# Second layer-norm statistics of the first twelve token tiles moved from bn_stats/bn_aggr on VectorE to accumulator outputs on VectorE and ScalarE, with later window gathers and TensorE warm-up matmuls

A Trainium2 kernel in raw Bass, reviewed for correctness before it was run.

## The reference

~~~python
import numpy as np
import jax
import jax.numpy as jnp
def _softmax(x, axis=-1):
    return jax.nn.softmax(x, axis=axis)
def _gelu(x):
    return jax.nn.gelu(x, approximate=True)
def _silu(x):
    return jax.nn.silu(x)
def _sigmoid(x):
    return jax.nn.sigmoid(x)
def _layernorm(x, axis=-1, eps=1e-05):
    m = jnp.mean(x, axis=axis, keepdims=True)
    v = jnp.var(x, axis=axis, keepdims=True)
    return (x - m) / jnp.sqrt(v + eps)
def _scatter_add(tgt, idx, src, axis=0):
    return tgt.at[idx].add(src)
def _segment_sum(src, seg, n):
    return jax.ops.segment_sum(src, seg, n)
kernel_name = 'mk_flamingo_gated_d1_seqx_r4_b667d5'
def setup_inputs(seed: int=0):
    np.random.seed(seed)
    _w = jnp.asarray
    def _rec_inputs():
        import jax
        import jax.numpy as jnp
        _rk = jax.random.key(seed)
        x = -0.0003929 + 0.9999 * jax.random.normal(jax.random.fold_in(_rk, 1), (4, 512, 256), jnp.float32)
        _lenS = 512 - jax.random.randint(jax.random.fold_in(_rk, 7), (4,), 0, max(1, 512 // 4) + 1, jnp.int32)
        _lenS2 = 1601 - jax.random.randint(jax.random.fold_in(_rk, 8), (4,), 0, max(1, 1601 // 4) + 1, jnp.int32)
        _ctx_1024P = jax.random.normal(jax.random.fold_in(_rk, 11), (4, 16, 256), jnp.float32)
        _ctx_1024c = jax.random.dirichlet(jax.random.fold_in(_rk, 511), 0.3 * jnp.ones((16,), jnp.float32), (4, 1601))
        _ctx_1024t = jnp.einsum('bsk,bkd->bsd', _ctx_1024c, _ctx_1024P)
        _ctx_1024t = _ctx_1024t * jax.lax.rsqrt(jnp.mean(jnp.square(_ctx_1024t)) + 1e-12) * 0.953939
        ctx_1024 = -0.000514642 + 1.00011 * (_ctx_1024t + 0.3 * jax.random.normal(jax.random.fold_in(_rk, 611), (4, 1601, 256), jnp.float32))
        itok_BxS_0_511 = jax.random.randint(jax.random.fold_in(_rk, 12), (4, 512), 0, 128, jnp.int32)
        _g = jax.random.normal(jax.random.fold_in(_rk, 9001), (2, 1), jnp.float32)
        _g = jnp.sign(_g) * jnp.maximum(jnp.abs(_g), 1.0) + (_g == 0) * 1.0
        g_xattn = _g[0]
        g_ffn = _g[1]
        return (x, ctx_1024, itok_BxS_0_511, g_xattn, g_ffn)
    x, ctx_1024, itok_BxS_0_511, g_xattn, g_ffn = _rec_inputs()
    def _L0_xattn_setup():
        import jax, jax.numpy as jnp
        import numpy as np
        Q_DIM = 256
        KV_DIM = 256
        D_ATTN = 256
        N_HEADS = 16
        HDIM = D_ATTN // N_HEADS
        LOOKBACK = 3
        KW = LOOKBACK + 1
        SCALE = HDIM ** (-0.5)
        B, LQ, LKV = (4, 1024, 128)
        def _split_heads(x):
            b, l, _ = x.shape
            return x.reshape(b, l, N_HEADS, HDIM).transpose(0, 2, 1, 3)
        key = jax.random.key(seed)
        ks = jax.random.split(key, 6)
        q = jax.random.normal(ks[0], (B, LQ, Q_DIM), dtype=jnp.float32)
        kv_src = jax.random.normal(ks[1], (B, LKV, KV_DIM), dtype=jnp.float32)
        seg_id = jnp.sort(jax.random.randint(ks[2], (B, LQ), 0, LKV), axis=-1)
        Wq = jax.random.normal(ks[3], (D_ATTN, Q_DIM), dtype=jnp.float32) * Q_DIM ** (-0.5)
        Wkv = jax.random.normal(ks[4], (2 * D_ATTN, KV_DIM), dtype=jnp.float32) * KV_DIM ** (-0.5)
        Wo = jax.random.normal(ks[5], (Q_DIM, D_ATTN), dtype=jnp.float32) * D_ATTN ** (-0.5)
        return {'q': q, 'kv_src': kv_src, 'seg_id': seg_id, 'Wq': Wq, 'Wkv': Wkv, 'Wo': Wo}
    _L0_xattn_all = _L0_xattn_setup()
    _L0_xattn_in = {k: v for k, v in _L0_xattn_all.items() if k in ('Wq', 'Wkv', 'Wo')}
    del _L0_xattn_all
    def _L0_ffn_setup():
        import jax, jax.numpy as jnp
        import numpy as np
        TOP_K = 2
        key = jax.random.key(seed)
        ks = jax.random.split(key, 6)
        B, S, H, F, E = (4, 512, 256, 1024, 8)
        scale = 0.02
        x = jax.random.normal(ks[0], (B, S, H), dtype=jnp.float32)
        gate_w = jax.random.normal(ks[1], (E, H), dtype=jnp.float32) * scale
        w1 = jax.random.normal(ks[2], (E, H, F), dtype=jnp.float32) * scale
        b1 = jnp.zeros((E, F), dtype=jnp.float32)
        w2 = jax.random.normal(ks[3], (E, F, H), dtype=jnp.float32) * scale
        b2 = jnp.zeros((E, H), dtype=jnp.float32)
        return {'x': x, 'gate_w': gate_w, 'w1': w1, 'b1': b1, 'w2': w2, 'b2': b2}
    _L0_ffn_all = _L0_ffn_setup()
    _L0_ffn_in = {k: v for k, v in _L0_ffn_all.items() if k in ('gate_w', 'w1', 'b1', 'w2', 'b2')}
    del _L0_ffn_all
    return {'x': x, 'ctx_1024': ctx_1024, 'itok_BxS_0_511': itok_BxS_0_511, 'g_xattn': g_xattn, 'g_ffn': g_ffn, 'L0_xattn_Wq': _L0_xattn_in['Wq'], 'L0_xattn_Wkv': _L0_xattn_in['Wkv'], 'L0_xattn_Wo': _L0_xattn_in['Wo'], 'L0_ffn_gate_w': _L0_ffn_in['gate_w'], 'L0_ffn_w1': _L0_ffn_in['w1'], 'L0_ffn_b1': _L0_ffn_in['b1'], 'L0_ffn_w2': _L0_ffn_in['w2'], 'L0_ffn_b2': _L0_ffn_in['b2']}
def reference(x, ctx_1024, itok_BxS_0_511, g_xattn, g_ffn, L0_xattn_Wq, L0_xattn_Wkv, L0_xattn_Wo, L0_ffn_gate_w, L0_ffn_w1, L0_ffn_b1, L0_ffn_w2, L0_ffn_b2):
    import jax
    import jax.numpy as jnp
    def _L0_xattn_ref(q, kv_src, seg_id, Wq, Wkv, Wo):
        import jax, jax.numpy as jnp
        import numpy as np
        Q_DIM = 256
        KV_DIM = 256
        D_ATTN = 256
        N_HEADS = 16
        HDIM = D_ATTN // N_HEADS
        LOOKBACK = 3
        KW = LOOKBACK + 1
        SCALE = HDIM ** (-0.5)
        B, LQ, LKV = (4, 1024, 128)
        def _split_heads(x):
            b, l, _ = x.shape
            return x.reshape(b, l, N_HEADS, HDIM).transpose(0, 2, 1, 3)
        b, lq, _ = q.shape
        lkv = kv_src.shape[1]
        qh = _split_heads(q @ Wq.T)
        kv = kv_src @ Wkv.T
        k, v = jnp.split(kv, 2, axis=-1)
        kh = _split_heads(k)
        vh = _split_heads(v)
        offsets = jnp.arange(KW)
        gather = seg_id[:, :, None] - offsets
        neg_mask = gather < 0
        gc = jnp.clip(gather, 0, lkv - 1)
        b_idx = jnp.arange(b)[:, None, None]
        k_sel = kh[b_idx, :, gc].transpose(0, 3, 1, 2, 4)
        v_sel = vh[b_idx, :, gc].transpose(0, 3, 1, 2, 4)
        scores = jnp.einsum('bhqd,bhqkd->bhqk', qh, k_sel) * SCALE
        neg_inf = jnp.finfo(scores.dtype).min
        scores = jnp.where(neg_mask[:, None, :, :], neg_inf, scores)
        probs = jax.nn.softmax(scores, axis=-1)
        out = jnp.einsum('bhqk,bhqkd->bhqd', probs, v_sel)
        out = out.transpose(0, 2, 1, 3).reshape(b, lq, D_ATTN)
        return out @ Wo.T
    def _L0_ffn_ref(x, gate_w, w1, b1, w2, b2):
        import jax, jax.numpy as jnp
        import numpy as np
        TOP_K = 2
        E = gate_w.shape[0]
        gate_logits = jnp.einsum('bsh,eh->bse', x, gate_w)
        gate_probs = jax.nn.softmax(gate_logits, axis=-1)
        top_v, top_i = jax.lax.top_k(gate_probs, TOP_K)
        onehot = jax.nn.one_hot(top_i, E, dtype=x.dtype)
        comb_w = jnp.einsum('bsk,bske->bse', top_v, onehot)
        out = jnp.zeros_like(x)
        for e in range(E):
            h = jax.nn.silu(jnp.einsum('bsh,hf->bsf', x, w1[e]) + b1[e])
            y = jnp.einsum('bsf,fh->bsh', h, w2[e]) + b2[e]
            out = out + y * comb_w[..., e:e + 1]
        return out
    x = x + jnp.tanh(g_xattn[0]) * _L0_xattn_ref(_layernorm(x, axis=-1), ctx_1024, itok_BxS_0_511, L0_xattn_Wq, L0_xattn_Wkv, L0_xattn_Wo)
    x = x + jnp.tanh(g_ffn[0]) * _L0_ffn_ref(_layernorm(x, axis=-1), L0_ffn_gate_w, L0_ffn_w1, L0_ffn_b1, L0_ffn_w2, L0_ffn_b2)
    return x
_drawn_inputs = setup_inputs
def setup_inputs(seed=0):
    import zlib
    import numpy as np
    out = dict(_drawn_inputs(seed))
    spreads = {'L0_ffn_b1': (0.0, 0.8), 'L0_ffn_b2': (0.0, 0.381)}
    factors = {}
    for name, (base, spread) in spreads.items():
        noise = np.random.default_rng([zlib.crc32(name.encode()), seed]).standard_normal(out[name].shape)
        drawn = base * np.exp(spread * noise) if base else spread * noise
        out[name] = jnp.asarray(drawn.astype(out[name].dtype))
    for name, factor in factors.items():
        out[name] = (out[name] * factor).astype(out[name].dtype)
    return out
~~~

## The kernel before

This version passed the check below.

Parts that the change does not touch are left out, as marked.

~~~python
from contextlib import ExitStack, nullcontext
import concourse.bass as bass
from concourse import mybir
P = 128
F32 = mybir.dt.float32
F16 = mybir.dt.float16
BF16 = mybir.dt.bfloat16
I32 = mybir.dt.int32
U8 = mybir.dt.uint8
U32 = mybir.dt.uint32
ALU = mybir.AluOpType
ACT = mybir.ActivationFunctionType
AX_X = mybir.AxisListType.X
HEADS, WIN, TOP_K = 16, 4, 2
EPS = 1e-5
MASKED = -3.0e38
X_SCALE, W_SCALE, H_SCALE = 64.0, 64.0, 4.0
W_UNSCALE = 1.0 / (H_SCALE * W_SCALE) / W_SCALE
def flamingo_layer(nc, x, ctx_in, seg, g_xattn, g_ffn, Wq, Wkv, Wo, gate_w, w1, b1, w2, b2, out):
    B, S, D = x.shape
    CTX = ctx_in.shape[1]
    E, _, F = w1.shape
    T = B * S // P
    TPB = S // P
    HD = D // HEADS
    KC = D // P
    FC = F // P
    NT = T * TOP_K + E - 1
    FULL = T * TOP_K
    N_TOK = B * S
    CHUNKS = CTX // P
    CTX_ROWS = CTX + WIN - 1
    SLOTS, HOME = 8, 4
    LATE = T - 4
    UNITS = 4 * E
    UC = KC * F // 2
    assert TPB == 4 and KC == 2 and FC == 8 and T == 16 and UNITS == 2 * T and D == 256
    XD = D + E
    b2_split = nc.dram_tensor("b2_split", (2, E, D), F16).ap()
    xd = nc.dram_tensor("tokens_split", (N_TOK, XD), F32).ap()
    kv_near = [nc.dram_tensor(f"near_rows_{b}", (P, 2 * D), F32).ap() for b in range(B)]
    kv_all = nc.dram_tensor("all_rows", (B * CTX_ROWS, 2 * D), F32).ap()
# ... lines 43 to 51 left out
    with ExitStack() as ctx:
        def sb(name, shape, dt):
            return ctx.enter_context(nc.sbuf_tensor(name, shape, dt))
        def sem(name):
            return ctx.enter_context(nc.semaphore(name))
# ... lines 57 to 59 left out
        WT = sb("WT", [P, 2, KC, D], F32)
# ... lines 61 to 202 left out
        ps = ctx.enter_context(nc.psum_tensor("ps", [P, 8, 512], F32))
# ... lines 204 to 217 left out
        ps_from = ps[:, 7, 256:512]
        ps_prev = ps[:, 7, 128:256]
        ps_list = ps[:, 7, :]
        ps_tile = ps[:, 3, :]
        kv_bank = [ps[:, i, :] for i in (4, 5, 6, 7)]
        ps_x16 = ps[:, 0, :].bitcast(F16)
        ps_h = [ps[:, 1:3, :].rearrange("p a c -> p (a c)"), ps[:, 3:5, :].rearrange("p a c -> p (a c)")]
        ps_y = [ps[:, 5, :], ps[:, 6, :]]
        names = """unused x_in0 x_in1 x_in2 x_in3 seg_in wkv_in ctx_in0 ctx_in1 wraw_in small_in w_in0 w_in1 consts cast_consts
            seg_f seg_top_ok seg_top_ps segt_ps segt_ok seg_max_ok seg_flag win_ok
            wkvT_ps wkvT_ok0 wkvT_ok1 ctxT_ps ctxT_ok0 ctxT_ok1 kv_ps kv_ok0 kv_ok1 kv_out0 kv_out1 kv_out2 kv_out3
            wT_ps wT_ok small_ps small_T gates_t b2_in b2_hi_ok b2_lo_ok b2_rows_in b2_split_out
            g_ctx g_ctxT_ps g_ctxT g_kv_ps g_kv g_stored
            stats1 aggr1 var1 rstd1_ok shift1_ok xn_ok xnT_ps xnT_ok q_ps sel_in0 sel_in1 sel_in2 sel_in3 sel_in4 sel_in5 sel_in6 sel_in7
            kprod scored masked topped shifted exped summed inverted prob_ok v_ok v_ok_dve aT_ps aT_ok o_ps
            x1_ok stats2 aggr2 var2_ok rstd2_ok shift2_ok x2_ok x2hi_ok xsplit_ok xd_out0 xd_out1 xd_out2 x2T_ps x2T_ok logit_ps logit_ok
            w_hi_ok w_lo_ok out_in
            rt rt_exp rt_ps b2_zeroed row_ps row_ok pad_hot_ok pad_ps pad_ok span_ps span_ok from_ps from_ok prev_ok tables list_ps tile_ps tile_ok prev_ps comb_in
            slot_w_ok gathered0 gathered1 gathered2 gathered3 xT_ps xT_ok h_ps silu_ok hhi_ok hlo_ok y_half y_ps y_low_ok y_ok scattered out_done""".split()
        s = {n: sem(n) for n in names}
        block = ctx.enter_context(nc.Block())
        def wait(eng, name, value):
            if not isinstance(value, int) or value > 0:
                eng.wait_ge(s[name], value)
        def slot(u):
            c = u % SLOTS
            if c < HOME:
                return sel[:, c, :, :]
            spot = 16 + 2 * (c - HOME)
            return w_parts[:, spot:spot + 2, :, :].rearrange("p u a c -> p (u a c)").bitcast(F32)\
                .rearrange("p (j c) -> p j c", j=WIN)
# ... lines 249 to 255 left out
        def logits_at(u):
            return ps_logit[:, 0:E] if u < LATE else ps_late[1][:, 0:E]
        def norm_call(u):
            return u // 2 if u < LATE else u - LATE // 2
        def tile_count(eng):
# ... lines 261 to 289 left out
        def _(sp):
# ... lines 291 to 295 left out
            def tokens_in(b):
                sp.dma_start(xs[:, TPB * b:TPB * b + TPB, :], x_v[:, TPB * b:TPB * b + TPB, :]).then_inc(s[f"x_in{b}"], 16)
            tokens_in(1)
            def chunk(n, done, src, dst):
                sp.dma_start(ctx_g, ctx_rows[bass.ds(src, P), :]).then_inc(s["g_ctx"], 16)
                sp.wait_ge(s["g_kv"], n + 1)
                sp.dma_start(kv_all[bass.ds(dst, P), :], kv_g).then_inc(s["g_stored"], 16)
                wait(sp, "g_stored", done * 16 + 16)
                sp.sem_inc(s["unused"], 1)
            general = flag(sp)
            with sp.If(general > 0):
                with sp.Fori(0, B) as b:
# ... lines 308 to 311 left out
                    for i in range(WIN - 1):
                        sp.dma_start(kv_all[bass.ds(b * CTX_ROWS + (CTX + i), 1), :], kv_g[P - 1:P, :])\
                            .then_inc(s["g_stored"], 16)
                    wait(sp, "g_stored", b * (16 * (CHUNKS + WIN)) + 16 * (CHUNKS + WIN))
                    sp.sem_inc(s["unused"], 1)
            for b in range(B):
# ... lines 318 to 325 left out
            def step(t):
# ... lines 327 to 338 left out
                if added:
                    sp.wait_ge(s["x1_ok"], t - 1)
                    sp.dma_start(out_v[t - 2], xs[:, t - 2, :]).then_inc(s["out_in"], 16)
                if t == 13:
                    for b in range(B):
# ... lines 344 to 361 left out
            tiles = tile_count(sp)
            wait(sp, "scattered", tiles * 16)
            sp.sem_inc(s["unused"], 1)
        @block.gpsimd
        def _(pool):
            pool.memset(ident[:, :], 0.0).then_inc(s["consts"], 1)
            pool.memset(not_ahead[:, :], 0.0).then_inc(s["consts"], 1)
            pool.memset(ones16[:, :], 1.0).then_inc(s["consts"], 1)
            pool.memset(half[:, :], -0.5).then_inc(s["consts"], 1)
            pool.memset(sixteen[:, :], 16.0).then_inc(s["consts"], 1)
# ... lines 372 to 384 left out
            pool.affine_select(out=far_ahead[:, :], in_=far_ahead[:, :], compare_op=ALU.not_equal, fill=4096.0, base=0,
                               pattern=[[-1, P]], channel_multiplier=1).then_inc(s["consts"], 1)
            def first_norms(n, some):
                pool.wait_ge(s["aggr1"], some.stop)
                pool.tensor_scalar(rstd1[:, some], mv1[:, some, 1], EPS, None, ALU.add).then_inc(s["var1"], 1)
                pool.wait_ge(s["var1"], 2 * n - 1)
                pool.tensor_tensor(rstd1[:, some], rstd1[:, some], half[:, some], ALU.pow).then_inc(s["rstd1_ok"], 1)
                pool.wait_ge(s["rstd1_ok"], n)
                pool.tensor_tensor(shift1[:, some], mv1[:, some, 0], rstd1[:, some], ALU.mult).then_inc(s["var1"], 1)
                pool.wait_ge(s["var1"], 2 * n)
                pool.tensor_scalar(shift1[:, some], shift1[:, some], -1.0, None, ALU.mult).then_inc(s["shift1_ok"], 1)
            first_norms(1, slice(0, TPB))
            pool.wait_ge(s["win_ok"], 1)
            general = flag(pool)
            with pool.If(general > 0):
                pool.wait_ge(s["g_stored"], 16 * B * (CHUNKS + WIN))
            def values(u):
                pool.wait_ge(s["prob_ok"], u + 1)
                v = slot(u)[:, :, D:2 * D].rearrange("p j (h d) -> p j h d", d=HD)
                pr = prob[:, u % 2, :, :].rearrange("p j (h o) -> p j h o", o=1).to_broadcast([P, WIN, HEADS, HD])
                pool.tensor_tensor(v, v, pr, ALU.mult).then_inc(s["v_ok"], 1)
            def norms(u, n):
                some, i = slice(u % 4, u % 4 + n), norm_call(u)
                pool.wait_ge(s["aggr2"], u + n)
                wait(pool, "x2_ok", u + n - 4)
                pool.tensor_scalar(var2[:, 0:n], mv2[:, some, 1], EPS, X_SCALE ** -2, ALU.add, ALU.mult)\
                    .then_inc(s["var2_ok"], 1)
                pool.wait_ge(s["var2_ok"], i + 1)
                pool.tensor_tensor(rstd2[:, some], var2[:, 0:n], half[:, 0:n], ALU.pow).then_inc(s["rstd2_ok"], 1)
                pool.wait_ge(s["rstd2_ok"], i + 1)
                for c in range(some.start, some.stop):
                    last = pool.tensor_scalar(shift2[:, c:c + 1], mv2[:, c:c + 1, 0], rstd2[:, c:c + 1], -1.0, ALU.mult,
                                              ALU.mult)
                last.then_inc(s["shift2_ok"], 1)
            def gather(u):
                if u % TPB == 0:
                    pool.wait_ge(s[f"kv_out{u // TPB}"], 16)
                wait(pool, "aT_ps", u - SLOTS + 1)
                window = slot(u).rearrange("p j c -> p (j c)")
                with pool.If(general < 1):
                    pool.indirect_dma_start(window, None, kv_near[u // TPB],
                                            bass.IndirectOffsetOnAxis(win_near[:, u:u + 1], 0))\
                        .then_inc(s[f"sel_in{u % SLOTS}"], 16)
                with pool.Else():
                    pool.indirect_dma_start(window, None, kv_all,
                                            bass.IndirectOffsetOnAxis(win_all[:, u:u + 1], 0))\
                        .then_inc(s[f"sel_in{u % SLOTS}"], 16)
            def remainder(u):
                n, m = u % 2, u % 3
                pool.wait_ge(s["x2hi_ok"], u + 1)
                pool.tensor_tensor(xsplit[:, m, D:2 * D], x2[:, n, :], xsplit[:, m, 0:D], ALU.subtract)\
                    .then_inc(s["xsplit_ok"], 1)
            for u in range(HOME):
                gather(u)
            first_norms(2, slice(TPB, T))
            pool.wait_ge(s["b2_hi_ok"], 1)
            pool.tensor_scalar(b2_raw[:, :], b2_raw[:, :], 16.0, None, ALU.mult).then_inc(s["b2_lo_ok"], 1)
            pool.wait_ge(s["b2_lo_ok"], 1)
            pool.tensor_tensor(b2_lo[:, :], b2_raw[:, :], b2_hi[:, :], ALU.subtract).then_inc(s["b2_lo_ok"], 1)
            for t in range(T - 1):
                if t >= 1:
                    values(t - 1)
                if t >= 4 and t % 2 == 0:
                    norms(t - 4, 2)
                if t + 4 < T:
                    gather(t + 4)
                if 4 <= t < T - 2:
                    remainder(t - 4)
            values(T - 2)
            remainder(T - 6)
            norms(T - 4, 1)
            remainder(T - 5)
            norms(T - 3, 1)
            remainder(T - 4)
            norms(T - 2, 1)
            remainder(T - 3)
            norms(T - 1, 1)
            remainder(T - 2)
            remainder(T - 1)
            pool.wait_ge(s["o_ps"], T)
            pool.memset(b2_wide, 0.0).then_inc(s["b2_zeroed"], 1)
# ... lines 466 to 470 left out
            def moe(q, k, live):
# ... lines 472 to 480 left out
                if live(4):
                    with filled(pool, tiles[0] if tiles else None, q + 4):
                        wait(pool, "slot_w_ok", q + 1)
                        pool.indirect_dma_start(xg[k], None, xd, bass.IndirectOffsetOnAxis(slot_row[:, at(q + 4)], 0))\
                            .then_inc(s[f"gathered{k}"], 16)
                if live(-1):
                    if q == 1:
                        pool.wait_ge(s["out_in"], 16 * T)
                    with filled(pool, tiles[0] if tiles else None, q - 1):
                        wait(pool, "scattered", q * 16 - 16)
                        pool.wait_ge(s["y_ok"], q)
                        pool.indirect_dma_start(out_rows, bass.IndirectOffsetOnAxis(slot_row[:, at(q - 1)], 0),
                                                y_sb[(k + 3) % 4], None, compute_op=ALU.add).then_inc(s["scattered"], 16)
            expert_steps(moe, 4, 1)
            wait(pool, "scattered", tiles[0] * 16)
            pool.sem_inc(s["unused"], 1)
        @block.scalar
        def _(act):
            act.dma_start(ctx0[:, 0, :], ctx_first[:, 0, :]).then_inc(s["ctx_in0"], 16)
            act.dma_start(xs[:, 0:TPB, :], x_v[:, 0:TPB, :]).then_inc(s["x_in0"], 16)
            act.dma_start(gates[:, 0:1], g_xattn.rearrange("(o n) -> o n", o=1).to_broadcast([P, 1]))\
                .then_inc(s["small_in"], 16)
# ... lines 503 to 523 left out
            def first_x(u):
                act.wait_ge(s["shift1_ok"], 1 if u < TPB else 2)
                wait(act, "xnT_ps", u - 1)
                act.activation(xn[:, u % 2, :], xs[:, u, :], ACT.Identity, scale=rstd1[:, u:u + 1],
                               bias=shift1[:, u:u + 1]).then_inc(s["xn_ok"], 1)
            def first_turned(u):
                act.wait_ge(s["xnT_ps"], u + 1)
                wait(act, "q_ps", u)
                act.activation(xnT[:, :, :].rearrange("p k c -> p (k c)"), ps_t[:, 0:256], ACT.Copy)\
                    .then_inc(s["xnT_ok"], 1)
            def exponentials(t):
                act.wait_ge(s["shifted"], t + 1)
                act.activation(weight[t % 2].rearrange("p j h -> p (j h)"),
                               score[t % 2].rearrange("p j h -> p (j h)"), ACT.Exp,
                               scale=float(HD) ** -0.5).then_inc(s["exped"], 1)
            def attended(u):
                act.wait_ge(s["aT_ps"], u + 1)
                wait(act, "o_ps", u)
                act.activation(aT[:, :, :].rearrange("p k c -> p (k c)"), ps_a[:, 0:256], ACT.Copy)\
                    .then_inc(s["aT_ok"], 1)
            def second_x(u):
                n, c = u % 2, u % 4
                act.wait_ge(s["shift2_ok"], norm_call(u) + 1)
                wait(act, "x2T_ps", u - 1)
                wait(act, "xsplit_ok", u - 1)
                act.activation(x2[:, n, :], xs[:, u, :], ACT.Identity, scale=rstd2[:, c:c + 1],
                               bias=shift2[:, c:c + 1]).then_inc(s["x2_ok"], 1)
            def first_half(u):
                act.wait_ge(s["x2_ok"], u + 1)
                wait(act, f"xd_out{u % 3}", 16 * (u // 3))
                act.activation(xsplit[:, u % 3, 0:D], x2[:, u % 2, :], ACT.Copy).then_inc(s["x2hi_ok"], 1)
            def token_out(u):
                act.wait_ge(s["xsplit_ok"], u + 1)
                act.dma_start(xd_v[u][:, 0:D], xsplit[:, u % 3, :].bitcast(F32)).then_inc(s[f"xd_out{u % 3}"], 16)
            def second_turned(u):
                act.wait_ge(s["x2T_ps"], u + 1)
                wait(act, "logit_ps", u)
                act.activation(x2T[:, :, :].rearrange("p k c -> p (k c)"), turned_at(u), ACT.Copy).then_inc(s["x2T_ok"], 1)
            def logits_kept(u):
                act.wait_ge(s["logit_ps"], u + 1)
                act.activation(logit[:, u, :], logits_at(u), ACT.Copy, scale=1.0 / X_SCALE).then_inc(s["logit_ok"], 1)
            first_x(0)
            act.wait_ge(s["wT_ps"], 1)
# ... lines 567 to 573 left out
            first_x(2)
            first_turned(1)
            act.wait_ge(s["kv_ps"], 4)
            act.activation(kv_sb[:, 3, :], kv_bank[3], ACT.Copy).then_inc(s["kv_ok0"], 1)
            act.wait_ge(s["small_ps"], 1)
            act.activation(gateT[:, :, :].rearrange("p k c -> p (k c)"), ps[:, 3, 0:KC * E], ACT.Copy)\
                .then_inc(s["small_T"], 1)
            act.activation(b1T[:, :], ps[:, 3, 64:64 + E * FC], ACT.Copy).then_inc(s["small_T"], 1)
            act.wait_ge(s["small_in"], 64)
            act.activation(tanh_g[:, :], gates[:, :], ACT.Tanh).then_inc(s["gates_t"], 1)
            act.wait_ge(s["b2_in"], 16)
            act.activation(b2_hi[:, :], b2_raw[:, :], ACT.Copy, scale=16.0).then_inc(s["b2_hi_ok"], 1)
            for t in range(T - 1):
                if t >= 5:
                    token_out(t - 5)
                if t + 3 < T:
                    first_x(t + 3)
                exponentials(t)
                if t >= 4:
                    second_x(t - 4)
                    first_half(t - 4)
                if t >= 1:
                    attended(t - 1)
                if t + 2 < T:
                    first_turned(t + 2)
                if t >= 5:
                    logits_kept(t - 5)
                if t >= 4:
                    second_turned(t - 4)
            logits_kept(T - 6)
            exponentials(T - 1)
# ... lines 605 to 618 left out
            act.wait_ge(s["rt"], RT_SHIFT)
            act.activation(r_ex[:, 0:LATE, :], r_tmp[:, 0:LATE, :], ACT.Exp).then_inc(s["rt_exp"], 1)
            logits_kept(T - 4)
            second_x(T - 2)
# ... lines 623 to 632 left out
            act.wait_ge(s["rt"], RT_SHIFT_LATE)
            act.activation(r_ex[:, LATE:T, :], r_tmp[:, LATE:T, :], ACT.Exp).then_inc(s["rt_exp"], 1)
            for u in (T - 2, T - 1):
                token_out(u)
            act.activation(var2[:, 0:1], half[:, 0:1], ACT.Silu).then_inc(s["unused"], 1)
            act.wait_ge(s["rt"], RT_COMB)
            act.dma_start(xd.rearrange("(t p) d -> p t d", p=P)[:, :, D:XD], r_comb[:, :, :]).then_inc(s["comb_in"], 16)
# ... lines 640 to 655 left out
            def split_weights(u):
                raw, to = unit_places(act, places, u)
                wait(act, "w_lo_ok", u - 1)
                act.activation(part(to, 0), place(raw), ACT.Copy, scale=W_SCALE).then_inc(s["w_hi_ok"], 1)
            act.wait_ge(s["rt"], RT_ORDER)
            for k in range(2):
# ... lines 662 to 664 left out
            def moe(q, k, live):
                if live(0):
                    n = k % 2
                    with filled(act, tiles, q):
                        e = act.value_load(tile_e[0:1, at(q)], min_val=0, max_val=E - 1)
                        biases = b1T[:, bass.ds(e * FC, FC)]
                        for c in range(FC):
                            if c % 4 == 0:
                                act.wait_ge(s["h_ps"], q * 2 + (c // 4 + 1))
                                wait(act, "hlo_ok", q * 2 - 4 + (c // 4 + 1))
                            act.activation(h32[n][:, c * P:c * P + P], ps_h[n][:, c * P:c * P + P], ACT.Silu,
                                           bias=biases[:, c:c + 1], scale=1.0 / (X_SCALE * W_SCALE))\
# ... lines 677 to 679 left out
                if q == 0:
                    act.wait_ge(s["from_ps"], 1)
                    act.activation(e_from[:, :], ps_from[0:E, 0:1], ACT.Copy).then_inc(s["from_ok"], 1)
                    act.wait_ge(s["from_ok"], 1)
                    act.activation(e_prev[:, :], ones16[0:E, :], ACT.Copy, scale=e_from[:, 0:1]).then_inc(s["prev_ok"], 1)
            act.wait_ge(s["rt"], RT_LIST)
            tiles = tile_count(act)
            expert_steps(moe, 2, 0)
        @block.tensor
        def _(pe):
# ... lines 690 to 693 left out
            pe.transpose(ps[0:1, 6, 0:T], seg_top[:, :], ident[0:T, 0:T]).then_inc(s["seg_top_ps"], 1)
            def context_turn(b, bank, first):
                for c in range(KC):
                    mm = pe.transpose(ps[:, bank, first + c * P:first + c * P + P], ctx0[:, b, c * P:c * P + P], ident[:, :])
# ... lines 698 to 737 left out
            def query(u):
                if u == 0:
                    pe.wait_ge(s["wT_ok"], 1)
                pe.wait_ge(s["xnT_ok"], u + 1)
                wait(pe, "kprod", u - 1)
                for c in range(KC):
                    mm = pe.matmul(ps_q[u % 2][:, 0:D], xnT[:, c, :], WqT[:, c, :], start=(c == 0), stop=(c == KC - 1))
                mm.then_inc(s["q_ps"], 1)
            def first_turn(u):
                pe.wait_ge(s["xn_ok"], u + 1)
                wait(pe, "xnT_ok", u)
                for c in range(KC):
                    mm = pe.transpose(ps_t[:, c * P:c * P + P], xn[:, u % 2, c * P:c * P + P], ident[:, :])
                mm.then_inc(s["xnT_ps"], 1)
            def values(u):
                wait(pe, "aT_ok", u)
                for c in range(KC):
                    if u < T - 1:
# ... lines 756 to 762 left out
            def outputs(u):
                pe.wait_ge(s["aT_ok"], u + 1)
                wait(pe, "x1_ok", u)
                for c in range(KC):
                    mm = pe.matmul(ps_o[:, 0:D], aT[:, c, :], WoT[:, c, :], start=(c == 0), stop=(c == KC - 1))
                mm.then_inc(s["o_ps"], 1)
            def second_turn(u):
                pe.wait_ge(s["x2_ok"], u + 1)
                if u < LATE:
                    wait(pe, "logit_ok", u)
                elif u == LATE:
                    pe.wait_ge(s["xnT_ok"], T)
                else:
                    pe.wait_ge(s["x2T_ok"], u)
                for c in range(KC):
                    mm = pe.transpose(turned_at(u)[:, c * P:c * P + P], x2[:, u % 2, c * P:c * P + P], ident[:, :])
                mm.then_inc(s["x2T_ps"], 1)
            def logits(u):
                pe.wait_ge(s["x2T_ok"], u + 1)
                if u == LATE:
                    pe.wait_ge(s["kprod"], T - 1)
                elif u > LATE:
                    pe.wait_ge(s["logit_ok"], u)
                for c in range(KC):
                    mm = pe.matmul(logits_at(u), x2T[:, c, :], gateT[:, c, :], start=(c == 0), stop=(c == KC - 1))
                mm.then_inc(s["logit_ps"], 1)
            first_turn(0)
            query(0)
            pe.wait_ge(s["ctx_in1"], 16)
            context_turn(1, 3, 0)
            context_turn(2, 3, 256).then_inc(s["ctxT_ps"], 1)
            context_turn(3, 2, 0).then_inc(s["ctxT_ps"], 1)
            keys_values(1)
            first_turn(1)
            pe.wait_ge(s["wT_ok"], 2)
            for b in range(2, B):
                keys_values(b)
            pe.wait_ge(s["small_in"], 64)
            for c in range(KC):
                pe.transpose(ps[:, 3, c * E:c * E + E], gate_raw[:, c * P:c * P + P], ident[0:E, 0:E])
            pe.transpose(ps[:, 3, 64:64 + E * FC], b1_raw, ident[0:E * FC, 0:E * FC]).then_inc(s["small_ps"], 1)
            query(1)
            first_turn(2)
            pe.wait_ge(s["small_T"], 2)
            pe.wait_ge(s["kv_ok0"], 3)
            pe.wait_ge(s["kv_ok1"], 1)
            for t in range(1, T - 1):
                query(t + 1)
                values(t - 1)
                if t + 2 < T:
                    first_turn(t + 2)
                if t >= 5:
                    logits(t - 5)
                outputs(t - 1)
                if t >= 4:
                    second_turn(t - 4)
            def spin(n):
                for _ in range(n):
                    pe.matmul(ps[:, 5, 0:2 * P], ones16[:, :], twice[:, :, :], start=True, stop=True)
            logits(T - 6)
            values(T - 2)
            second_turn(T - 5)
            outputs(T - 2)
            values(T - 1)
            second_turn(T - 4)
            logits(T - 5)
            outputs(T - 1)
            logits(T - 4)
            second_turn(T - 3)
            spin(2)
            logits(T - 3)
            second_turn(T - 2)
            spin(2)
            logits(T - 2)
# ... lines 837 to 842 left out
            last = r_cum[:, :, T - 1:T].rearrange("p e o -> p (e o)")
            pe.matmul(ps_members, ones16[:, :], last, start=True, stop=True).then_inc(s["rt_ps"], 1)
            pe.matmul(ps_row, ones16[:, :], last, start=True, stop=False)
            pe.matmul(ps_row, far_ahead[:, :], r_m16[:, 0, :], start=False, stop=False)
            pe.matmul(ps_row, ident16[:, :], row16[:, :], start=False, stop=True).then_inc(s["row_ps"], 1)
            pe.matmul(ps_base, not_ahead[:, :], r_m16[:, :, :], start=True, stop=False)
            pe.matmul(ps_base, ones16[:, :], r_cum[:, :, :].rearrange("p e t -> p t e"), start=False, stop=True)\
# ... lines 850 to 853 left out
            pe.matmul(ps_span[0:E, 1:2], r_first[0:1, :], ident[0:1, 0:1], start=True, stop=False)
            pe.matmul(ps_span[0:E, 1:2], r_tf[0:1, :], ident[0:1, 0:1], start=False, stop=True).then_inc(s["span_ps"], 1)
            def rows_into_list(first, last):
                for n in range(first, last):
                    mm = pe.matmul(ps_list[:, 1:NT + 1], row_hot[:, n // 2, :, n % 2], col_tok[:, n // 2, :, n % 2],
# ... lines 859 to 874 left out
            pe.wait_ge(s["pad_ok"], 1)
            pe.matmul(ps_tile[:, 0:NT], e_pad[:, :], e_new[:, :], start=True, stop=True).then_inc(s["tile_ps"], 1)
            pe.wait_ge(s["rt"], RT_ROWS + 2)
            rows_into_list(16, 24)
# ... lines 879 to 901 left out
            def down_chunk(q, n, c, first, e):
# ... lines 903 to 913 left out
                else:
                    pe.matmul(ps_y[n][:, 0:D], lo, rhi, start=False, stop=False)
                    pe.matmul(sides, hi, both, start=False, stop=True).then_inc(s["y_ps"], 1)
            def turn(q):
                pe.wait_ge(s[f"gathered{q % 4}"], 16 * (q // 4 + 1))
# ... lines 919 to 932 left out
            def moe(q, k, live):
# ... lines 934 to 967 left out
                else:
# ... lines 969 to 975 left out
                    for c in range(FC):
                        if c % 4 == 0:
                            wait(pe, "hlo_ok", q * 2 - 1 + c // 4)
                        if live(1):
                            up_chunk(q + 1, n, c, up_first)
# ... lines 981 to 993 left out
        def _(dve):
# ... lines 995 to 1002 left out
            dve.wait_ge(s["cast_consts"], 4)
            v.tensor_scalar(steps[:, :], iota[:, 0:T], float(P), None, ALU.mult).then_inc(s["cast_consts"], 1)
            v.tensor_tensor(eye[:, :, :], spread_mid(iota[:, 0:E], E),
                            iota[:, 0:E].rearrange("p (e o) -> p e o", o=1).to_broadcast([P, E, E]), ALU.is_equal)\
# ... lines 1007 to 1020 left out
            for j in range(WIN):
                v.tensor_scalar(mask[:, :, j], segt[:, :], float(j), MASKED, ALU.is_lt, ALU.mult)
            v.tensor_scalar(win_f[:, :], segt[:, :], float(1 - WIN), 0.0, ALU.add, ALU.max).then_inc(s["segt_ok"], 1)
            dve.wait_ge(s["segt_ok"], 2)
            v.tensor_scalar(win_near[:, :], win_f[:, :], float(P - WIN), None, ALU.min)
            for b in range(B):
                last = v.tensor_scalar(win_all[:, TPB * b:TPB * b + TPB], win_f[:, TPB * b:TPB * b + TPB],
                                       float(CTX - 1), float(b * CTX_ROWS), ALU.min, ALU.add)
            last.then_inc(s["win_ok"], 1)
            dve.wait_ge(s["seg_top_ps"], 1)
            v.tensor_reduce(seg_max[:, :], ps[0:1, 6, 0:T], AX_X, ALU.max).then_inc(s["seg_max_ok"], 1)
            dve.wait_ge(s["seg_max_ok"], 1)
            v.tensor_scalar(general_i[:, :], seg_max[:, :], float(P), None, ALU.is_ge).then_inc(s["seg_flag"], 1)
            dve.wait_ge(s["wkvT_ps"], 1)
            v.tensor_copy(WkvT[:, 1, :], ps[:, 3, :]).then_inc(s["wkvT_ok1"], 1)
            def first_norm(b):
                dve.wait_ge(s[f"x_in{b}"], 16)
                for t in range(TPB * b, TPB * b + TPB):
                    v.bn_stats(st1[:, t, :], xs[:, t, :]).then_inc(s["stats1"], 1)
                for t in range(TPB * b, TPB * b + TPB):
                    dve.wait_ge(s["stats1"], t + 1)
# ... lines 1042 to 1052 left out
            def step(t):
                now, added = tiles_in(t, 0, -2)
                c, n = t % SLOTS, t % 2
                if now:
# ... lines 1057 to 1066 left out
                    m = mask[:, t, :].rearrange("p (j o) -> p j o", o=1).to_broadcast([P, WIN, HEADS])
                    v.tensor_tensor(score[n], score[n], m, ALU.add).then_inc(s["masked"], 1)
                    dve.wait_ge(s["masked"], t + 1)
                    v.tensor_reduce(top[:, :], score[n].rearrange("p j h -> p h j"), AX_X, ALU.max)\
                        .then_inc(s["topped"], 1)
                    dve.wait_ge(s["topped"], t + 1)
                    v.tensor_tensor(score[n], score[n], spread_mid(top[:, :], WIN), ALU.subtract)\
                        .then_inc(s["shifted"], 1)
                if added:
                    residual(t - 2)
                if now:
                    dve.wait_ge(s["exped"], t + 1)
                    wait(dve, "v_ok", t - 1)
                    v.tensor_reduce(den[:, :], weight[n].rearrange("p j h -> p h j"), AX_X, ALU.add)\
                        .then_inc(s["summed"], 1)
                    dve.wait_ge(s["summed"], t + 1)
                    v.reciprocal(rden[:, :], den[:, :]).then_inc(s["inverted"], 1)
                    dve.wait_ge(s["inverted"], t + 1)
                    v.tensor_tensor(prob[:, n, :, :], weight[n], spread_mid(rden[:, :], WIN), ALU.mult)\
                        .then_inc(s["prob_ok"], 1)
                if added:
                    second_moments(t - 2)
            def residual(u):
                if u == 0:
                    dve.wait_ge(s["gates_t"], 1)
                dve.wait_ge(s["o_ps"], u + 1)
                row = xs[:, u, :]
                v.scalar_tensor_tensor(out=row, in0=ps_o[:, 0:D], scalar=tanh_g[:, 0:1], in1=row,
                                       op0=ALU.mult, op1=ALU.add).then_inc(s["x1_ok"], 1)
                dve.wait_ge(s["x1_ok"], u + 1)
                v.bn_stats(st2[:, :], row).then_inc(s["stats2"], 1)
            def second_moments(u):
                dve.wait_ge(s["stats2"], u + 1)
                wait(dve, "shift2_ok", norm_call(u - 4) + 1 if u >= 4 else 0)
                v.bn_aggr(mv2[:, u % 4, :], st2[:, :]).then_inc(s["aggr2"], 1)
            for t in range(T):
                step(t)
            dve.wait_ge(s["prob_ok"], T)
            for c in range(KC):
                part_v = slot(T - 1)[:, :, D + c * P:D + c * P + P].rearrange("p j (h d) -> p j h d", d=HD)
                pr = prob[:, (T - 1) % 2, :, c * HEADS // 2:c * HEADS // 2 + HEADS // 2]\
                    .rearrange("p j (h o) -> p j h o", o=1).to_broadcast([P, WIN, HEADS // 2, HD])
                v.tensor_tensor(part_v, part_v, pr, ALU.mult).then_inc(s["v_ok_dve"], 1)
            residual(T - 2)
            second_moments(T - 2)
            v.tensor_scalar(gate2[:, :], tanh_g[:, 1:2], W_UNSCALE * W_SCALE, None, ALU.mult)
            done = [0]
            def link(ins):
                done[0] += 1
# ... lines 1116 to 1119 left out
            experts = iota[:, 0:E]
            def shifted_logits(some):
                dve.wait_ge(s["logit_ok"], some.stop)
                link(v.tensor_reduce(r_mx[:, some], logit[:, some, :], AX_X, ALU.max))
                link(v.tensor_tensor(r_tmp[:, some, :], logit[:, some, :], by_expert(r_mx[:, some]), ALU.subtract))
            def choose(some, part):
                n = some.stop - some.start
                dve.wait_ge(s["rt_exp"], part + 1)
# ... lines 1128 to 1251 left out
            def halves(q, n, h):
                cols = slice(512 * h, 512 * h + 512)
                dve.wait_ge(s["silu_ok"], q * FC + 4 * (h + 1))
                wait(dve, "y_ps" if h else "y_half", q - 1)
                v.tensor_scalar(h_hi[n][:, cols], h32[n][:, cols], H_SCALE, None, ALU.mult).then_inc(s["hhi_ok"], 1)
                dve.wait_ge(s["hhi_ok"], q * 2 + (h + 1))
# ... lines 1258 to 1284 left out
            def tokens_in_place(q, n):
                with filled(dve, tiles, q + 2):
                    dve.wait_ge(s["xT_ps"], q + 3)
                    wait(dve, "h_ps", q * 2 + 2)
                    v.tensor_copy(xT[n].rearrange("p a c -> p (a c)"), ps_x16[:, 0:512]).then_inc(s["xT_ok"], 1)
            def rows_out(q, k, m):
# ... lines 1291 to 1300 left out
RT_SHIFT, RT_SHIFT_LATE, RT_CUM, RT_COMB, RT_FIRST, RT_HOT, RT_ROWS, RT_ORDER = 2, 12, 21, 22, 29, 34, 39, 45
RT_SLOT, RT_LIST, RT_PREV, RT_PLACES = 49, 52, 56, 57
TURN_AT = 2
TABLES = 3
_INS = ["x", "ctx_1024", "itok_BxS_0_511", "g_xattn", "g_ffn", "L0_xattn_Wq", "L0_xattn_Wkv", "L0_xattn_Wo",
        "L0_ffn_gate_w", "L0_ffn_w1", "L0_ffn_b1", "L0_ffn_w2", "L0_ffn_b2"]
def kernel(**inputs):
# ... lines 1308 to 1313 left out
    for name in _INS:
        a = _np.ascontiguousarray(inputs[name])
        arrays[f"in_{name}"] = a
        args.append(nc.dram_tensor(f"in_{name}", a.shape, _mybir.dt.from_np(a.dtype), kind="ExternalInput").ap())
    shape = inputs["x"].shape
    args.append(nc.dram_tensor("out_0", shape, _mybir.dt.float32, kind="ExternalOutput").ap())
# ... lines 1320 to 1323 left out
~~~

## The change

The change takes work off VectorE in the attention loop. For tiles below `LATE`, the residual instruction also accumulates the row sum. A ScalarE `Square` with scale `-D` and that sum as bias then accumulates D³ times the variance, and GpSimd rescales both when it forms `rstd2` and `shift2`. The square's elementwise result is not needed, so it goes into a half of `xn`. Gathers 4 to 7 are spread over later steps, and twenty spare matmuls keep TensorE warm at the start of the loop.

~~~diff
--- before.py
+++ after.py
@@ -229,9 +229,9 @@
             wT_ps wT_ok small_ps small_T gates_t b2_in b2_hi_ok b2_lo_ok b2_rows_in b2_split_out
             g_ctx g_ctxT_ps g_ctxT g_kv_ps g_kv g_stored
             stats1 aggr1 var1 rstd1_ok shift1_ok xn_ok xnT_ps xnT_ok q_ps sel_in0 sel_in1 sel_in2 sel_in3 sel_in4 sel_in5 sel_in6 sel_in7
             kprod scored masked topped shifted exped summed inverted prob_ok v_ok v_ok_dve aT_ps aT_ok o_ps
-            x1_ok stats2 aggr2 var2_ok rstd2_ok shift2_ok x2_ok x2hi_ok xsplit_ok xd_out0 xd_out1 xd_out2 x2T_ps x2T_ok logit_ps logit_ok
+            x1_ok squared stats2 aggr2 var2_ok rstd2_ok shift2_ok x2_ok x2hi_ok xsplit_ok xd_out0 xd_out1 xd_out2 x2T_ps x2T_ok logit_ps logit_ok
             w_hi_ok w_lo_ok out_in
             rt rt_exp rt_ps b2_zeroed row_ps row_ok pad_hot_ok pad_ps pad_ok span_ps span_ok from_ps from_ok prev_ok tables list_ps tile_ps tile_ok prev_ps comb_in
             slot_w_ok gathered0 gathered1 gathered2 gathered3 xT_ps xT_ok h_ps silu_ok hhi_ok hlo_ok y_half y_ps y_low_ok y_ok scattered out_done""".split()
         s = {n: sem(n) for n in names}
@@ -404,18 +404,23 @@
                 pr = prob[:, u % 2, :, :].rearrange("p j (h o) -> p j h o", o=1).to_broadcast([P, WIN, HEADS, HD])
                 pool.tensor_tensor(v, v, pr, ALU.mult).then_inc(s["v_ok"], 1)
             def norms(u, n):
                 some, i = slice(u % 4, u % 4 + n), norm_call(u)
-                pool.wait_ge(s["aggr2"], u + n)
                 wait(pool, "x2_ok", u + n - 4)
-                pool.tensor_scalar(var2[:, 0:n], mv2[:, some, 1], EPS, X_SCALE ** -2, ALU.add, ALU.mult)\
-                    .then_inc(s["var2_ok"], 1)
+                if u < LATE:
+                    pool.wait_ge(s["squared"], u + n)
+                    pool.tensor_scalar(var2[:, 0:n], mv2[:, some, 1], X_SCALE ** -2 / D ** 3, X_SCALE ** -2 * EPS,
+                                       ALU.mult, ALU.add).then_inc(s["var2_ok"], 1)
+                else:
+                    pool.wait_ge(s["aggr2"], u + n - LATE)
+                    pool.tensor_scalar(var2[:, 0:n], mv2[:, some, 1], EPS, X_SCALE ** -2, ALU.add, ALU.mult)\
+                        .then_inc(s["var2_ok"], 1)
                 pool.wait_ge(s["var2_ok"], i + 1)
                 pool.tensor_tensor(rstd2[:, some], var2[:, 0:n], half[:, 0:n], ALU.pow).then_inc(s["rstd2_ok"], 1)
                 pool.wait_ge(s["rstd2_ok"], i + 1)
                 for c in range(some.start, some.stop):
-                    last = pool.tensor_scalar(shift2[:, c:c + 1], mv2[:, c:c + 1, 0], rstd2[:, c:c + 1], -1.0, ALU.mult,
-                                              ALU.mult)
+                    last = pool.tensor_scalar(shift2[:, c:c + 1], mv2[:, c:c + 1, 0], rstd2[:, c:c + 1],
+                                              -1.0 / D if u < LATE else -1.0, ALU.mult, ALU.mult)
                 last.then_inc(s["shift2_ok"], 1)
             def gather(u):
                 if u % TPB == 0:
                     pool.wait_ge(s[f"kv_out{u // TPB}"], 16)
@@ -445,10 +450,10 @@
                 if t >= 1:
                     values(t - 1)
                 if t >= 4 and t % 2 == 0:
                     norms(t - 4, 2)
-                if t + 4 < T:
-                    gather(t + 4)
+                for u in ((), (4,), (5,), (6, 7))[t] if t < 4 else (t + 4,) if t + 4 < T else ():
+                    gather(u)
                 if 4 <= t < T - 2:
                     remainder(t - 4)
             values(T - 2)
             remainder(T - 6)
@@ -540,8 +545,14 @@
                 act.wait_ge(s["aT_ps"], u + 1)
                 wait(act, "o_ps", u)
                 act.activation(aT[:, :, :].rearrange("p k c -> p (k c)"), ps_a[:, 0:256], ACT.Copy)\
                     .then_inc(s["aT_ok"], 1)
+            def squares(u):
+                n = (u + 3) % 2 if u + 3 <= LATE else 0
+                act.wait_ge(s["x1_ok"], u + 1)
+                act.wait_ge(s["xnT_ps"], u + 2 if u + 3 <= LATE else T - 1)
+                act.activation(xn[:, n, :], xs[:, u, :], ACT.Square, scale=-float(D), bias=mv2[:, u % 4, 0:1],
+                               accum_out=mv2[:, u % 4, 1:2]).then_inc(s["squared"], 1)
             def second_x(u):
                 n, c = u % 2, u % 4
                 act.wait_ge(s["shift2_ok"], norm_call(u) + 1)
                 wait(act, "x2T_ps", u - 1)
@@ -585,8 +596,10 @@
             act.activation(b2_hi[:, :], b2_raw[:, :], ACT.Copy, scale=16.0).then_inc(s["b2_hi_ok"], 1)
             for t in range(T - 1):
                 if t >= 5:
                     token_out(t - 5)
+                if 3 <= t < LATE + 3:
+                    squares(t - 3)
                 if t + 3 < T:
                     first_x(t + 3)
                 exponentials(t)
                 if t >= 4:
@@ -785,8 +798,11 @@
                     pe.wait_ge(s["logit_ok"], u)
                 for c in range(KC):
                     mm = pe.matmul(logits_at(u), x2T[:, c, :], gateT[:, c, :], start=(c == 0), stop=(c == KC - 1))
                 mm.then_inc(s["logit_ps"], 1)
+            def spin(n, bank=5):
+                for _ in range(n):
+                    pe.matmul(ps[:, bank, 0:2 * P], ones16[:, :], twice[:, :, :], start=True, stop=True)
             first_turn(0)
             query(0)
             pe.wait_ge(s["ctx_in1"], 16)
             context_turn(1, 3, 0)
@@ -806,20 +822,21 @@
             pe.wait_ge(s["small_T"], 2)
             pe.wait_ge(s["kv_ok0"], 3)
             pe.wait_ge(s["kv_ok1"], 1)
             for t in range(1, T - 1):
+                if t == 1:
+                    spin(10, 4)
                 query(t + 1)
+                if t == 1:
+                    spin(10, 4)
                 values(t - 1)
                 if t + 2 < T:
                     first_turn(t + 2)
                 if t >= 5:
                     logits(t - 5)
                 outputs(t - 1)
                 if t >= 4:
                     second_turn(t - 4)
-            def spin(n):
-                for _ in range(n):
-                    pe.matmul(ps[:, 5, 0:2 * P], ones16[:, :], twice[:, :, :], start=True, stop=True)
             logits(T - 6)
             values(T - 2)
             second_turn(T - 5)
             outputs(T - 2)
@@ -1083,22 +1100,27 @@
                     v.reciprocal(rden[:, :], den[:, :]).then_inc(s["inverted"], 1)
                     dve.wait_ge(s["inverted"], t + 1)
                     v.tensor_tensor(prob[:, n, :, :], weight[n], spread_mid(rden[:, :], WIN), ALU.mult)\
                         .then_inc(s["prob_ok"], 1)
-                if added:
+                if added and t - 2 >= LATE:
                     second_moments(t - 2)
             def residual(u):
                 if u == 0:
                     dve.wait_ge(s["gates_t"], 1)
                 dve.wait_ge(s["o_ps"], u + 1)
                 row = xs[:, u, :]
-                v.scalar_tensor_tensor(out=row, in0=ps_o[:, 0:D], scalar=tanh_g[:, 0:1], in1=row,
-                                       op0=ALU.mult, op1=ALU.add).then_inc(s["x1_ok"], 1)
-                dve.wait_ge(s["x1_ok"], u + 1)
-                v.bn_stats(st2[:, :], row).then_inc(s["stats2"], 1)
+                if u < LATE:
+                    wait(dve, "shift2_ok", norm_call(u - 4) + 1 if u >= 4 else 0)
+                    v.scalar_tensor_tensor(out=row, in0=ps_o[:, 0:D], scalar=tanh_g[:, 0:1], in1=row, op0=ALU.mult,
+                                           op1=ALU.add, accum_out=mv2[:, u % 4, 0:1]).then_inc(s["x1_ok"], 1)
+                else:
+                    v.scalar_tensor_tensor(out=row, in0=ps_o[:, 0:D], scalar=tanh_g[:, 0:1], in1=row, op0=ALU.mult,
+                                           op1=ALU.add).then_inc(s["x1_ok"], 1)
+                    dve.wait_ge(s["x1_ok"], u + 1)
+                    v.bn_stats(st2[:, :], row).then_inc(s["stats2"], 1)
             def second_moments(u):
-                dve.wait_ge(s["stats2"], u + 1)
-                wait(dve, "shift2_ok", norm_call(u - 4) + 1 if u >= 4 else 0)
+                dve.wait_ge(s["stats2"], u + 1 - LATE)
+                wait(dve, "shift2_ok", norm_call(u - 4) + 1)
                 v.bn_aggr(mv2[:, u % 4, :], st2[:, :]).then_inc(s["aggr2"], 1)
             for t in range(T):
                 step(t)
             dve.wait_ge(s["prob_ok"], T)
~~~

## The check

The check is the build for the chip, then a run in the instruction-level simulator with its race detector on. The run must end, and the outputs must be finite and agree with the reference within bounds. The ways it can end:

A. it passes
B. a data race: two accesses to the same memory (SBUF, PSUM or DRAM) that nothing orders, a PSUM bank conflict among them
C. a semaphore race: a wait that different increments can meet, or an increment or clear that is not ordered with a wait and can change what the wait sees
D. deadlock or hang: instructions wait on each other for ever, whether the build finds the cycle, the simulator stops, or the run times out
E. NaN or inf turns up in an output or on the way
F. wrong values: finite, but they differ from the reference by more than the check allows
G. a read of memory that was never written or still holds another tile's data, or an access out of bounds
H. the build refuses the kernel: no space, an operand or instruction that the hardware rules do not allow, or a check of the builder such as low-precision accumulation
I. the chip stops the program with an error

## The review, before the run

**Numerics.** The sum goes to `mv2[.., 0]`. `Square(-D*x + sum)` accumulates D²·Σ(x−m)² = D³·var. GpSimd multiplies by `X_SCALE ** -2 / D ** 3` and adds `X_SCALE ** -2 * EPS`, which matches the old `(var+eps)*X_SCALE**-2`. The shift uses `-1.0 / D`. All of this is fp32 and correct.

**Counts.**
- `squares(t - 3)` runs for t = 3..14, so u = 0..11 and `squared` reaches 12. GpSimd's two-tile calls wait for 2, 4, .., 12.
- `stats2` and `aggr2` now start at tile 12. Their waits subtract `LATE`, and `norms(12, 1)` waits for 1.
- `gather` still covers 4..15 once each: 4, 5, (6, 7), then t+4.

**`mv2`.** VectorE rewrites slot u%4 only after `shift2_ok` reaches `norm_call(u - 4) + 1`, so GpSimd has finished with u−4. ScalarE reads the sum after `x1_ok`. GpSimd reads both columns after `squared`. Safe.

**Deadlock.** `squares(t-3)` needs `residual(t-3)` from VectorE step t−1. That needs `outputs(t-3)` from TensorE step t−2 and older norms. Neither needs ScalarE step t. No cycle found.

**Warm-up matmuls.** They write bank 4 after `kv_ok0`/`kv_ok1` show the key/value banks evacuated. The bank assignments of `ps_q` and `ps_t` and the definition of `twice` are not shown, so a small doubt remains.

**Build.** `accum_out` on `scalar_tensor_tensor` and on `activation` is fp32 into a [P, 1] slice. It looks legal.

**`xn` as scratch: the least trusted place.** `xn` has two halves, indexed u%2. `first_x(u)` writes one, and TensorE's `first_turn(u)` reads it. At ScalarE step t the new call is `squares(t - 3)`, followed by `first_x(t + 3)`. With u = t−3, `n = (u + 3) % 2` is t%2.

The previous step ran `first_x(t + 2)`, which filled half (t+2)%2 = t%2. That is the same half. The free half is the other one, which `first_x(t + 3)` is about to overwrite. The index should have been that of `first_x(u + 6)`, not u+3.

The guard does not help. `act.wait_ge(s["xnT_ps"], u + 2 ...)` asks for t−1 turns. `first_turned(t + 1)` in the previous step already waited for t+2. Protecting the chosen half would need t+3.

Numbers at t = 3:
- ScalarE step 2 ran `first_x(5)` into `xn[:, 1]`.
- `squares(0)` computes n = 3%2 = 1 and waits for `x1_ok` ≥ 1 and `xnT_ps` ≥ 2.
- TensorE reads `xn[:, 1]` in `first_turn(5)`, in its step 3 after `query(4)` and `values(2)`.
- `x1_ok` = 1 follows `outputs(0)` of TensorE step 1, which orders only turns up to 3 before the square.
- In the other direction, `first_turn(5)` waits for `xn_ok` ≥ 6 (from `first_x(5)`) and `xnT_ok` ≥ 5. `values(2)` before it depends on `v_ok`, then `prob_ok`, then `exped` from ScalarE step 2. None of these comes after `squares(0)`.

So ScalarE's write and TensorE's read of `xn[:, 1]` are unordered. As the Trainium skill's architecture overview says, the engines run independently unless a semaphore joins them.

In practice the square probably lands first. `residual(0)` precedes the `prob_ok` that lets `values(2)` proceed, so tile 5's query would be built from squares. The same collision recurs for t = 3..12. The `else` branch (t = 13, 14) uses half 0 after 15 turns and is correct. Values would be wrong too, but the race detector should speak first.

A 4%, B 82%, C 1%, D 2%, E 1%, F 5%, G 2%, H 3%, I 0%

Forecast: B

## The result

The version failed with a data race.

~~~text
RaceCondition: Single-core race (core 0)
WRITE(xn) without proper synchronization with prior op WRITE(xn) which is Activation instruction #31, but this WRITE is only synchronized with Activation instructions through #30.
Prior Instruction I-1856 : ACT Activation wait:S[xnT_ps]>=4 out=[dt.float32@xn_set+256:[[512, 128], [1, 256]]] in=[dt.float32@xs_set+1280:[[4096, 128], [1, 256]], dt.float32@shift1_set+5:[[16, 128], [1, 1]], dt.float32@rstd1_set+5:[[16, 128], [1, 1]], 0] func=ActivationFunctionType.Identity  update:S[xn_ok]++1
Current Instruction I-1867 : ACT Activation wait:S[xnT_ps]>=2 out=[dt.float32@xn_set+256:[[512, 128], [1, 256]], dt.float32@mv2_set+1:[[8, 128], [1, 1]]] in=[dt.float32@xs_set:[[4096, 128], [1, 256]], dt.float32@mv2_set:[[8, 128], [1, 1]], -256, 0] func=ActivationFunctionType.Square  update:S[squared]++1
~~~

## The repair

A later version passed the same check. Against the failing version:

~~~diff
--- before.py
+++ after.py
@@ -523,39 +523,42 @@
                 act.activation(kv_g, ps[:, 5, :], ACT.Copy).then_inc(s["g_kv"], 1)
             with act.If(general > 0):
                 with act.Fori(0, B * (CHUNKS + 1)) as n:
                     chunk(n)
             act.wait_ge(s["kv_ps"], 1)
             act.activation(kv_sb[:, 0, :], kv_bank[0], ACT.Copy).then_inc(s["kv_ok0"], 1)
             def first_x(u):
                 act.wait_ge(s["shift1_ok"], 1 if u < TPB else 2)
                 wait(act, "xnT_ps", u - 1)
+                wait(act, "squared", u - 5)
                 act.activation(xn[:, u % 2, :], xs[:, u, :], ACT.Identity, scale=rstd1[:, u:u + 1],
                                bias=shift1[:, u:u + 1]).then_inc(s["xn_ok"], 1)
             def first_turned(u):
                 act.wait_ge(s["xnT_ps"], u + 1)
                 wait(act, "q_ps", u)
                 act.activation(xnT[:, :, :].rearrange("p k c -> p (k c)"), ps_t[:, 0:256], ACT.Copy)\
                     .then_inc(s["xnT_ok"], 1)
             def exponentials(t):
                 act.wait_ge(s["shifted"], t + 1)
                 act.activation(weight[t % 2].rearrange("p j h -> p (j h)"),
                                score[t % 2].rearrange("p j h -> p (j h)"), ACT.Exp,
                                scale=float(HD) ** -0.5).then_inc(s["exped"], 1)
             def attended(u):
                 act.wait_ge(s["aT_ps"], u + 1)
                 wait(act, "o_ps", u)
                 act.activation(aT[:, :, :].rearrange("p k c -> p (k c)"), ps_a[:, 0:256], ACT.Copy)\
                     .then_inc(s["aT_ok"], 1)
             def squares(u):
-                n = (u + 3) % 2 if u + 3 <= LATE else 0
+                n, turned = (u % 2, u + 5) if u < T - 6 else (0, T - 1)
                 act.wait_ge(s["x1_ok"], u + 1)
-                act.wait_ge(s["xnT_ps"], u + 2 if u + 3 <= LATE else T - 1)
+                act.wait_ge(s["xnT_ps"], turned)
+                if u == T - 5:
+                    act.wait_ge(s["squared"], u)
                 act.activation(xn[:, n, :], xs[:, u, :], ACT.Square, scale=-float(D), bias=mv2[:, u % 4, 0:1],
                                accum_out=mv2[:, u % 4, 1:2]).then_inc(s["squared"], 1)
             def second_x(u):
                 n, c = u % 2, u % 4
                 act.wait_ge(s["shift2_ok"], norm_call(u) + 1)
                 wait(act, "x2T_ps", u - 1)
                 wait(act, "xsplit_ok", u - 1)
                 act.activation(x2[:, n, :], xs[:, u, :], ACT.Identity, scale=rstd2[:, c:c + 1],
                                bias=shift2[:, c:c + 1]).then_inc(s["x2_ok"], 1)
~~~

## Which parts matter

Each of these was run through the same check:

- only the part of the repair at lines 532 to 532 (from `act.activation(xn[:, u % 2, :], xs[:, u, :], ACT.Identity, scale=rstd1`) of the failing version: failed with a data race, as before
- only the part of the repair at lines 550 to 552 (from `n = (u + 3) % 2 if u + 3 <= LATE else 0`) of the failing version: failed with a data race, as before

## Why

`squares(u)` throws its elementwise result into a half of `xn`, and it picks the half that holds live data. At ScalarE step t the call is `squares(t - 3)`, and `n = (u + 3) % 2` gives t % 2. The step before ran `first_x(t + 2)`, which wrote `xn[:, u % 2, :]`, again half t % 2. Nothing makes sure that this tile has been transposed by then.

The guard cannot cover it. `act.wait_ge(s["xnT_ps"], u + 2 if u + 3 <= LATE else T - 1)` asks for t − 1 turns. Turn number t + 3, made by `first_turn(t + 2)`, is the one that proves `first_x(t + 2)` has been written and read.

The tool's operands identify the trip. The prior instruction reads `xs_set+1280`, which is tile 5 at 256 columns each, with `shift1_set+5` and `rstd1_set+5`, and waits `xnT_ps` >= 4. That is `first_x(5)`, run in ScalarE step 2. The current instruction is a `Square` that reads `xs_set` at tile 0, has scale −256, and waits `xnT_ps` >= 2. That is `squares(0)` in step 3. Both write `xn_set+256`, the second half.

ScalarE has by then also waited for five turns in `first_turned(4)`. Five turns prove `first_x(4)`, while `first_x(5)` needs a sixth. So, among ScalarE's activations, the second write is ordered only behind those before `first_x(5)`, as the message says. The same wrong half also leaves the read in `first_turn(5)` unordered against the square; the message reports only the write pair.

The repair has two halves, and each was run alone and still failed with a data race.

- **In `squares`:** `n, turned = (u % 2, u + 5) if u < T - 6 else (0, T - 1)` moves the scratch to the other half. That half last held `first_x(u + 4)`. Turn u + 5 waits for that write through `xn_ok` and has read it, so `xnT_ps` >= u + 5 closes both the write-write and the read-write pair.
- **In `first_x`:** the half u % 2 is the one that `first_x(t + 3)`, issued right after the square, will overwrite. `wait(act, "squared", u - 5)` orders that write behind `squares(t - 3)`, because t + 3 − 5 = t − 2 squares must have finished. Without it, by the code, the first half of the repair moves the collision one instruction later; that run's message is not printed. With it alone, `squares(0)` still lands on `first_x(5)`.

Together they cure the fault: the square now waits until the last tile in its half has been turned, and the next fill of that half waits for the square.

For u = 10 and 11 both squares use half 0 after the same 15 turns, and the repair adds `if u == T - 5:` with a wait for eleven squares. Whether that line is needed is not settled. It was not run apart from the other lines of `squares`. `token_out(9)`, which comes before `squares(11)` in ScalarE's code, already waits for `xsplit_ok` >= 10. That follows `first_half(9)`, an activation issued after `squares(10)`.

The moved gathers, the warm-up matmuls, the new counts of `stats2` and `aggr2`, the `mv2` guards and the rescaling have nothing to do with the failure. The repair leaves them alone and the later version passes.

## On a chip

It would very probably do harm, though that was not run: even if ScalarE's two writes land in order, nothing keeps the square from landing in `xn[:, 1, :]` before TensorE's `first_turn(5)` reads it, and tile 5's query would then be built from squares. This rests on the code and on the Trainium skill's architecture overview, which says that engines run in parallel and meet only through semaphores. For the pair left after moving the scratch, a square and then `first_x` on the same engine, nothing shown says whether a chip would get it wrong without the added wait.

## The review in hindsight

The letter and the cause were right. The deciding step was to put the scratch index next to the previous step's write: "The previous step ran `first_x(t + 2)`, which filled half (t+2)%2 = t%2." The review then counted that the guard asked for t − 1 turns where t + 3 were needed, and its example sets out `squares(0)` and `first_x(5)`, both in `xn[:, 1]`, the two instructions the tool named.

Three points fall short. The review argued the race as ScalarE's write against TensorE's read, while the tool stopped at the two ScalarE writes; the review's own turn count covers that pair too, but it never said that two writes of one engine need ordering.

It also wrote that the index "should have been that of `first_x(u + 6)`", and noted that `first_x(t + 3)` was about to overwrite that half, without asking what would order that write behind the square. The run of the `squares` part alone shows that this index, even with the new turn count, still races.

Finally, it called the `else` branch correct because it "uses half 0 after 15 turns". That counts turns only; `squares(10)` and `squares(11)` share half 0, and 15 turns do not order one behind the other. An order does seem to exist through `token_out(9)`, but the review did not look for it, and the repair adds a wait there.

## What to carry to other kernels

When a discarded result is parked in a half of a double buffer, write down which tile last filled that half, and check that the guard's count covers both that fill and its reader. Then check the next instruction that fills the half: in an SBUF buffer, some semaphore wait or an explicit drain must order it behind the scratch write, even when both run on one engine, because the race detector does not take issue order for completion there. Moving a scratch write to the free half without adding that second wait still raced here.
